# A change to a kernel

A Trainium2 kernel in raw Bass for eight cores. Each change is traced through the code before it is run; then its result is given, and at the end why.

## The inputs

From the reference program:

~~~python
kernel_name = 'mk_recurrent_d1_jaxref_1024_746985'
def setup_inputs(seed: int = 0):
    np.random.seed(seed)
    _w = jnp.asarray
    def _L0_attn_setup():
        import jax, jax.numpy as jnp
        import numpy as np
        N, B, C = (288, 64, 1024)
        H = 16
        P_PER_TASK = 4
        NUM_TASKS = 7
        def _prompt_mask(n, p, num_tasks, dtype):
            P = (num_tasks + 1) * p
            r = jnp.arange(n)[:, None]
            c = jnp.arange(n)[None, :]
            blocked = (c < P) & ~((r < P) & (r >= c // p * p))
            return jnp.where(blocked, -jnp.inf, 0.0).astype(dtype)
        key = jax.random.key(seed)
        k1, k2, k3 = jax.random.split(key, 3)
        x = jax.random.normal(k1, (N, B, C), dtype=jnp.float32)
        Wqkv = jax.random.normal(k2, (3 * C, C), dtype=jnp.float32) * 0.02
        bqkv = jnp.zeros((3 * C,), dtype=jnp.float32)
        Wproj = jax.random.normal(k3, (C, C), dtype=jnp.float32) * 0.02
        bproj = jnp.zeros((C,), dtype=jnp.float32)
        return {'x': x, 'Wqkv': Wqkv, 'bqkv': bqkv, 'Wproj': Wproj, 'bproj': bproj}
    _L0_attn_in = _L0_attn_setup()
    def _L0_ffn_setup():
        import jax, jax.numpy as jnp
        import numpy as np
        B, S, D_IN, D_OUT, N_COMP = (4, 2048, 1024, 1024, 8)
        key = jax.random.key(seed)
        kx, ksw, kcw = jax.random.split(key, 3)
        sel_lim = (6.0 / (D_IN + D_OUT * N_COMP)) ** 0.5
        comp_lim = (6.0 / (D_OUT + D_IN)) ** 0.5
        return {'x': jax.random.normal(kx, (B, S, D_IN), dtype=jnp.float32), 'sel_w': jax.random.uniform(ksw, (D_OUT * N_COMP, D_IN), minval=-sel_lim, maxval=sel_lim, dtype=jnp.float32), 'sel_b': jnp.zeros((D_OUT * N_COMP,), dtype=jnp.float32), 'comp_w': jax.random.uniform(kcw, (N_COMP, D_OUT, D_IN), minval=-comp_lim, maxval=comp_lim, dtype=jnp.float32), 'comp_b': jnp.zeros((N_COMP, D_OUT), dtype=jnp.float32)}
    _L0_ffn_in = _L0_ffn_setup()
    _d = {
        "L0_attn_x": _L0_attn_in["x"],
        "L0_attn_Wqkv": _L0_attn_in["Wqkv"],
        "L0_attn_bqkv": _L0_attn_in["bqkv"],
        "L0_attn_Wproj": _L0_attn_in["Wproj"],
        "L0_attn_bproj": _L0_attn_in["bproj"],
        "L0_ffn_sel_w": _L0_ffn_in["sel_w"],
        "L0_ffn_sel_b": _L0_ffn_in["sel_b"],
        "L0_ffn_comp_w": _L0_ffn_in["comp_w"],
        "L0_ffn_comp_b": _L0_ffn_in["comp_b"],
    }
    _x0 = _d["L0_attn_x"]
    _d["L0_attn_x"] = jax.random.normal(jax.random.fold_in(jax.random.key(seed), 1), (4, 4096, 1024), dtype=_x0.dtype)
    del _x0
    return _d
~~~

## The kernel

This version passes the check below.

~~~python
import numpy as np
from contextlib import ExitStack
import concourse.bass as bass
import concourse.mybir as mybir
from concourse.bass_utils import run_bass_kernel_spmd
F32 = mybir.dt.float32
BF16 = mybir.dt.bfloat16
U16 = mybir.dt.uint16
AF = mybir.ActivationFunctionType
ALU = mybir.AluOpType
AX = mybir.AxisListType
NCORES = 8
NSEQ = 4
IBC = 512
NT = 16
CM = 1024
KC = 8
NC = 8
HD = 64
SCALE = float(HD) ** -0.5
NCOMP = 8
NXT = 7
NRING = 8
NQKV = 96
NH = 128
NPIECE = 24 + 2 * 64 + 8
def half_of(h):
    return h // 16, (h // 2) % 8, h % 2
def cmp_steps(h):
    oc, w, half = half_of(h)
    return oc * 14 + (w - 1) * 2 + half + 1
def av_unit(h):
    j = (h - 6) // 3
    return j if h >= 6 and h % 3 == 0 and j < 32 else None
def proj_after(h):
    if h == NH - 1:
        return [5, 6, 7]
    return [(h - 107) // 4] if h >= 107 and (h - 107) % 4 == 0 else []
def group_order():
    groups = []
    for h in range(NH):
        groups += [("s", h), ("c", h)]
        for oc in proj_after(h):
            groups += [("p", 2 * oc), ("p", 2 * oc + 1)]
    return groups
def piece_order():
    pieces = [("q", i) for i in range(24)]
    for kind, at in group_order():
        if at % 2 == 0:
            pieces.append((kind, at // 2))
    return pieces
GROUPS = group_order()
PIECES = piece_order()
GROUP_AT = {g: i for i, g in enumerate(GROUPS)}
PIECE_AT = {g: i for i, g in enumerate(PIECES)}
def gate_at(h):
    g = h - 18
    if g < 0 or g % 16 > 1:
        return None
    return g // 16, g % 16
def qkv_unit(c, comp, tb):
    if c < 2:
        return tb * 6 + c * 3 + comp
    return 24 + (c - 2) * 12 + comp * 4 + tb
def build_program():
    nc = bass.Bass("TRN2", target_bir_lowering=False)
    x_h = nc.dram_tensor("x", [NSEQ, IBC, CM], F32, kind="ExternalInput").ap()
    w_h = nc.dram_tensor("w", [NPIECE, 128, 1024], F32, kind="ExternalInput").ap()
    xf_h = nc.dram_tensor("xf", [NC, 128, 2048], F32, kind="ExternalInput").ap()
    bt_h = nc.dram_tensor("btab", [128, 160], F32, kind="ExternalInput").ap()
    aw_h = nc.dram_tensor("awgt", [2, 2, 16, NSEQ, IBC], BF16, kind="Internal").ap()
    out_h = nc.dram_tensor("out", [NC, 128, 2048], F32, kind="ExternalOutput").ap()
    es0 = ExitStack()
    es_q = ExitStack()
    es_g = ExitStack()
    es_x = ExitStack()
    es_r = ExitStack()
    def sb(es, name, shape, dt):
        return es.enter_context(nc.sbuf_tensor(name, shape, dt))
    xnT = sb(es0, "xnT", [128, KC, 2048], BF16)
    ring = sb(es0, "ring", [128, NRING, KC, 128], BF16)
    Mx = sb(es0, "Mx", [128, 2, 1024], F32)
    Cb = sb(es0, "Cb", [128, 2, 1024], BF16)
    mask = sb(es0, "mask", [128, 2, 1024], U16)
    Aw = sb(es0, "Aw", [128, 1024], BF16)
    smd = sb(es0, "smd", [128, 1024], F32)
    smm = sb(es0, "smm", [128, 256], F32)
    smz = sb(es0, "smz", [128, 256], F32)
    smr = sb(es0, "smr", [128, 256], F32)
    abuf = sb(es0, "abuf", [128, 2, 2048], BF16)
    P2 = sb(es0, "P2", [128, 2048], BF16)
    T1 = sb(es0, "T1", [128, 1024], F32)
    ident = sb(es0, "ident", [128, 128], BF16)
    Zr = sb(es0, "Zr", [128, 62], BF16)
    bt = sb(es0, "bt", [128, 160], F32)
    eps_t = sb(es0, "eps_t", [128, 1], F32)
    bn6 = sb(es0, "bn6", [128, 2, 12], F32)
    mv = sb(es0, "mv", [128, NT, 2], F32)
    std = sb(es0, "std", [128, NT], F32)
    rstd = sb(es0, "rstd", [128, NT], F32)
    nmr = sb(es0, "nmr", [128, NT], F32)
    vA = sb(es0, "vA", [128, NC + 1, 2048], BF16)
    vT = vA[:, 1:NC + 1, :]
    attnT = vA[:, 0:NC, :]
    qk = sb(es_q, "qk", [128, 3, 2, 2048], BF16)
    prod = sb(es_q, "prod", [128, 2, 2048], BF16)
    es_q.close()
    Fg = sb(es_g, "Fg", [128, NC, 2, 1024], BF16)
    xt = sb(es_x, "xt", [128, NXT, CM], F32)
    xnb = sb(es_x, "xnb", [128, 2, CM], BF16)
    es_x.close()
    xre = sb(es_r, "xre", [128, 8, 1024], F32)
    es_r.close()
    es_g.close()
    outs = abuf[:].rearrange("p a f -> p (a f)").bitcast(F32).rearrange("p (a f) -> p a f", a=2)
    psum = [es0.enter_context(nc.psum_tensor(f"slot{i}", [128, 1024], F32)) for i in range(3)]
    aux = es0.enter_context(nc.psum_tensor("aux", [128, 1024], F32))
    def qkv_bank(u):
        return psum[(u % 6) // 2][:, (u % 2) * 512:(u % 2) * 512 + 512]
    def slot(kind, at):
        return psum[GROUP_AT[kind, at] % 3]
    def aux_bank(i):
        return aux[:, (i % 2) * 512:(i % 2) * 512 + 512]
    def sem(name):
        return es0.enter_context(nc.semaphore(name))
    const_ok = sem("const_ok")
    aw_out = sem("aw_out")
    ab_in = [sem("ab_in0"), sem("ab_in1")]
    bt_in = sem("bt_in")
    x_in = [sem(f"x_in{i}") for i in range(NXT)]
    stat_ok = sem("stat_ok")
    var_ok = sem("var_ok")
    std_ok = sem("std_ok")
    rsq_ok = sem("rsq_ok")
    rs_ok = sem("rs_ok")
    xn_ok = sem("xn_ok")
    tr_pe = sem("tr_pe")
    tr_out = sem("tr_out")
    w_in = [sem(f"w_in{i}") for i in range(NRING)]
    qkv_pe = sem("qkv_pe")
    qkv_out = sem("qkv_out")
    prod_ok = sem("prod_ok")
    sc_pe = sem("sc_pe")
    sm_step = sem("sm_step")
    dif_ok = sem("dif_ok")
    exp_ok = sem("exp_ok")
    a_ok = sem("a_ok")
    s_pe = sem("s_pe")
    c_pe = sem("c_pe")
    s0_out = sem("s0_out")
    c_out = sem("c_out")
    mask_ok = sem("mask_ok")
    max_ok = sem("max_ok")
    cp_ok = sem("cp_ok")
    p2_ok = sem("p2_ok")
    t1_ok = sem("t1_ok")
    av_ok = sem("av_ok")
    xr_in = [sem(f"xr_in{i}") for i in range(8)]
    fg_ok = sem("fg_ok")
    proj_pe = sem("proj_pe")
    gate_ok = sem("gate_ok")
    out_ok = sem("out_ok")
    o_done = [sem("o_done0"), sem("o_done1")]
    def rows_of(t):
        return t // 4, slice((t % 4) * 128, (t % 4) * 128 + 128)
    def sync_program(e):
        for t in range(NT):
            nn, rows = rows_of(t)
            if t >= NXT:
                e.wait_ge(xn_ok, t - NXT + 1)
            e.dma_start(out=xt[:, t % NXT, :], in_=x_h[nn, rows, :]).then_inc(x_in[t % NXT], 16)
            if t == 3:
                e.dma_start(out=bt[:], in_=bt_h).then_inc(bt_in, 16)
        e.wait_ge(tr_pe, NT)
        for p in range(8):
            load_rows(e, p)
        e.wait_ge(a_ok, 1)
        for bq in range(4):
            for n2 in range(2):
                e.dma_start(out=aw_h[n2, :, :, :, bq * 128:bq * 128 + 128].rearrange("a h m b -> (a h) m b"),
                            in_=Aw[bq * 32:bq * 32 + 32, n2 * 512:n2 * 512 + 512].rearrange("p (m b) -> p m b", m=NSEQ)
                            ).then_inc(aw_out, 16)
        e.wait_ge(aw_out, 128)
        for j in range(32):
            c, n = j // 4, j % 4
            if j >= 2:
                e.wait_ge(p2_ok, j - 1)
            for hh in range(2):
                e.dma_start(out=abuf[hh * 64:hh * 64 + 64, j % 2, :],
                            in_=aw_h[n // 2, n % 2, 2 * c + hh].rearrange("m b -> (m b)").unsqueeze(0).broadcast_to(
                                (64, 2048))).then_inc(ab_in[j % 2], 16)
        for p in range(14):
            store_rows(e, p)
            if p < 8:
                load_rows(e, p + 8)
        store_rows(e, 14)
        store_rows(e, 15)
        e.wait_ge(o_done[0], 16 * 8)
        e.wait_ge(o_done[1], 16 * 8)
    def load_rows(e, p):
        e.dma_start(out=xre[:, p % 8, :],
                    in_=xf_h[p // 2, :, (p % 2) * 1024:(p % 2) * 1024 + 1024]).then_inc(xr_in[p % 8], 16)
    def store_rows(e, p):
        e.wait_ge(out_ok, p + 1)
        e.dma_start(out=out_h[p // 2, :, (p % 2) * 1024:(p % 2) * 1024 + 1024],
                    in_=outs[:, p % 2, :]).then_inc(o_done[p % 2], 16)
    def tensor_program(e):
        def weight(i):
            return ring[:, i % NRING]
        def weight_wait(i):
            e.wait_ge(w_in[i % NRING], 16 * (i // NRING + 1))
        def tile_transposes(t):
            e.wait_ge(xn_ok, t + 1)
            if t >= 2:
                e.wait_ge(tr_out, t - 1)
            bank = aux_bank(t).bitcast(BF16)
            for k in range(KC):
                tr = e.transpose(bank[:, k * 128:(k + 1) * 128], xnb[:, t % 2, k * 128:(k + 1) * 128], ident[:])
            tr.then_inc(tr_pe, 1)
        def qkv_matmuls(c, comp, tb):
            u, i = qkv_unit(c, comp, tb), c * 3 + comp
            if u >= 6:
                e.wait_ge(qkv_out, u - 5)
            for k in range(KC):
                mm = e.matmul(qkv_bank(u), weight(i)[:, k, :], xnT[:, k, tb * 512:(tb + 1) * 512],
                              start=(k == 0), stop=(k == KC - 1))
            mm.then_inc(qkv_pe, 1)
        def score_matmuls(j):
            c, n = j // 4, j % 4
            e.wait_ge(prod_ok, j + 1)
            pj = prod[:, j % 2, :].rearrange("p (m b) -> p m b", m=NSEQ)
            row = (n % 2) * 16 + 2 * c
            for bq in range(4):
                mm = e.matmul(aux[bq * 32:bq * 32 + 32, (n // 2) * 512:(n // 2) * 512 + 512],
                              Zr[:, 30 - row:62 - row], pj[:, :, bq * 128:bq * 128 + 128],
                              start=(c == 0 and n % 2 == 0), stop=(c == NC - 1 and n % 2 == 1))
            mm.then_inc(sc_pe, 1)
        def slot_wait(kind, at):
            g = GROUP_AT[kind, at] - 3
            if g < 0:
                return
            kind, at = GROUPS[g]
            if kind == "c":
                e.wait_ge(c_out, at + 1)
            elif kind == "p":
                e.wait_ge(gate_ok, at + 1)
            elif half_of(at)[1] == 0:
                e.wait_ge(s0_out, half_of(at)[0] * 2 + at % 2 + 1)
            else:
                e.wait_ge(max_ok, cmp_steps(at))
        def half_matmuls(kind, at, rows):
            i = PIECE_AT[kind, at // 2]
            if at % 2 == 0:
                weight_wait(i)
            slot_wait(kind, at)
            ps = slot(kind, at)
            for q in range(2):
                tok = (at % 2) * 1024 + q * 512
                for k in range(KC):
                    mm = e.matmul(ps[:, q * 512:(q + 1) * 512], weight(i)[:, k, :], rows[:, k, tok:tok + 512],
                                  start=(k == 0), stop=(k == KC - 1))
            return mm
        e.wait_ge(const_ok, 6)
        for t in range(4):
            tile_transposes(t)
        for tb in range(4):
            e.wait_ge(tr_out, 4 * tb + 4)
            for i in range(6):
                if tb == 0:
                    weight_wait(i)
                qkv_matmuls(i // 3, i % 3, tb)
                if tb < 3 and i in (1, 2, 4, 5):
                    tile_transposes(4 * tb + 4 + (1, 2, 4, 5).index(i))
        for c in range(2, NC):
            for comp in range(3):
                weight_wait(c * 3 + comp)
                for tb in range(4):
                    qkv_matmuls(c, comp, tb)
                    at = comp * 4 + tb
                    if c == 2 and at % 3 == 2:
                        score_matmuls(2 * (at // 3))
                        score_matmuls(2 * (at // 3) + 1)
                    elif at % 3 == 2:
                        score_matmuls((c - 1) * 4 + at // 3)
        e.wait_ge(qkv_out, NQKV)
        for h in range(NH):
            half_matmuls("s", h, xnT).then_inc(s_pe, 1)
            if h == 0:
                score_matmuls(28)
                score_matmuls(29)
            half_matmuls("c", h, xnT).then_inc(c_pe, 1)
            if h == 0:
                score_matmuls(30)
                score_matmuls(31)
            for oc in proj_after(h):
                if oc == 0:
                    e.wait_ge(av_ok, 32)
                for half in range(2):
                    half_matmuls("p", 2 * oc + half, attnT).then_inc(proj_pe, 1)
    def scalar_program(e):
        def square_root(t):
            e.wait_ge(var_ok, t + 1)
            e.activation(std[:, t:t + 1], mv[:, t, 1:2], AF.Sqrt, bias=eps_t[:]).then_inc(std_ok, 1)
        def normalize(t):
            e.wait_ge(rs_ok, t + 1)
            if t >= 2:
                e.wait_ge(tr_pe, t - 1)
            e.activation(xnb[:, t % 2, :], xt[:, t % NXT, :], AF.Identity, scale=rstd[:, t:t + 1],
                         bias=nmr[:, t:t + 1]).then_inc(xn_ok, 1)
        def qkv_evict(c, comp, tb):
            u = qkv_unit(c, comp, tb)
            e.wait_ge(qkv_pe, u + 1)
            if comp < 2 and c >= 3:
                e.wait_ge(prod_ok, (c - 2) * 4)
            dst = vT[:, c, tb * 512:(tb + 1) * 512] if comp == 2 else qk[:, c % 3, comp, tb * 512:(tb + 1) * 512]
            e.activation(dst, qkv_bank(u), AF.Identity, bias=bt[:, c * 3 + comp:c * 3 + comp + 1]).then_inc(qkv_out, 1)
        def ffn_evict(h):
            oc, w, half = half_of(h)
            if w == 0:
                e.wait_ge(s_pe, h + 1)
                if oc:
                    e.wait_ge(max_ok, cmp_steps(h - 2))
                col = 24 + oc * 8
                e.activation(Mx[:, half, :], slot("s", h)[:], AF.Identity,
                             bias=bt[:, col:col + 1]).then_inc(s0_out, 1)
                dst = Fg[:, oc, half, :]
            else:
                if cmp_steps(h) > 2:
                    e.wait_ge(cp_ok, cmp_steps(h) - 2)
                dst = Cb[:, cmp_steps(h) % 2, :]
            e.wait_ge(c_pe, h + 1)
            col = 88 + oc * 8 + w
            e.activation(dst, slot("c", h)[:], AF.Identity, bias=bt[:, col:col + 1]).then_inc(c_out, 1)
        def gate(oc, half):
            e.wait_ge(cp_ok, oc * 14 + 12 + half + 1)
            e.activation(Fg[:, oc, half, :], Fg[:, oc, half, :], AF.Silu).then_inc(fg_ok, 1)
        e.wait_ge(const_ok, 6)
        square_root(0)
        for t in range(4):
            square_root(t + 1)
            normalize(t)
        e.wait_ge(bt_in, 16)
        for tb in range(4):
            for i in range(6):
                if tb < 3 and i in (0, 1, 3, 4):
                    t = 4 * tb + 4 + (0, 1, 3, 4).index(i)
                    if t + 1 < NT:
                        square_root(t + 1)
                    normalize(t)
                qkv_evict(i // 3, i % 3, tb)
        for c in range(2, NC):
            for comp in range(3):
                for tb in range(4):
                    qkv_evict(c, comp, tb)
        for h in range(NH):
            ffn_evict(h)
            if h == 1:
                e.wait_ge(dif_ok, 1)
                e.activation(smd[:], smd[:], AF.Exp, scale=SCALE).then_inc(exp_ok, 1)
            if gate_at(h):
                gate(*gate_at(h))
        gate(7, 0)
        gate(7, 1)
    def vector_program(e):
        def statistics(t):
            b = bn6[:, t % 2, :]
            e.wait_ge(x_in[t % NXT], 16 * (t // NXT + 1))
            if t >= 2:
                e.wait_ge(var_ok, t - 1)
            e.bn_stats(b[:, 0:6], xt[:, t % NXT, 0:512]).then_inc(stat_ok, 1)
            e.bn_stats(b[:, 6:12], xt[:, t % NXT, 512:1024]).then_inc(stat_ok, 1)
            e.wait_ge(stat_ok, 2 * t + 2)
            e.bn_aggr(mv[:, t, :], b).then_inc(var_ok, 1)
        def inverse_root(t):
            e.wait_ge(std_ok, t + 1)
            e.reciprocal(rstd[:, t:t + 1], std[:, t:t + 1]).then_inc(rsq_ok, 1)
            e.wait_ge(rsq_ok, t + 1)
            e.scalar_tensor_tensor(out=nmr[:, t:t + 1], in0=mv[:, t, 0:1], scalar=-1.0, in1=rstd[:, t:t + 1],
                                   op0=ALU.mult, op1=ALU.mult).then_inc(rs_ok, 1)
        def tile_evict(t):
            e.wait_ge(tr_pe, t + 1)
            e.tensor_copy(out=xnT[:, :, t * 128:(t + 1) * 128],
                          in_=aux_bank(t).bitcast(BF16).rearrange("p (k b) -> p k b", k=KC)).then_inc(tr_out, 1)
        def products(j):
            c, n = j // 4, j % 4
            e.wait_ge(qkv_out, qkv_unit(c, 1, 3) + 1)
            if j >= 2:
                e.wait_ge(sc_pe, j - 1)
            q_n = qk[:, c % 3, 0, n * 512:(n + 1) * 512].unsqueeze(1).broadcast_to((128, NSEQ, 512))
            e.tensor_tensor(out=prod[:, j % 2, :].rearrange("p (m b) -> p m b", m=NSEQ),
                            in0=qk[:, c % 3, 1, :].rearrange("p (m b) -> p m b", m=NSEQ),
                            in1=q_n, op=ALU.mult).then_inc(prod_ok, 1)
        def by_m(tile):
            return tile[:].rearrange("p (a m b) -> p a m b", a=2, m=NSEQ)
        def by_b(tile):
            return tile[:].rearrange("p (a m b) -> p a b m", a=2, m=NSEQ)
        def over_m(tile):
            return tile[:].rearrange("p (a b) -> p a b", a=2).unsqueeze(2).broadcast_to((128, 2, NSEQ, 128))
        def softmax_head():
            e.wait_ge(sc_pe, 32)
            e.tensor_reduce(out=smm[:], in_=by_b(aux), axis=AX.X, op=ALU.max).then_inc(sm_step, 1)
            e.wait_ge(sm_step, 1)
            e.tensor_tensor(out=by_m(smd), in0=by_m(aux), in1=over_m(smm), op=ALU.subtract).then_inc(dif_ok, 1)
        def softmax_tail():
            e.wait_ge(exp_ok, 1)
            e.tensor_reduce(out=smz[:], in_=by_b(smd), axis=AX.X, op=ALU.add).then_inc(sm_step, 1)
            e.wait_ge(sm_step, 2)
            e.reciprocal(smr[:], smz[:]).then_inc(sm_step, 1)
            e.wait_ge(sm_step, 3)
            e.tensor_tensor(out=by_m(Aw), in0=by_m(smd), in1=over_m(smr), op=ALU.mult).then_inc(a_ok, 1)
        def compare(h):
            oc, w, half = half_of(h)
            n = cmp_steps(h)
            ps = slot("s", h)
            col = 24 + oc * 8 + w
            e.wait_ge(s_pe, h + 1)
            if w == 1:
                e.wait_ge(s0_out, oc * 2 + half + 1)
            else:
                e.wait_ge(max_ok, n - 2)
            if n > 2:
                e.wait_ge(cp_ok, n - 2)
            e.scalar_tensor_tensor(out=mask[:, n % 2, :], in0=ps[:], scalar=bt[:, col:col + 1], in1=Mx[:, half, :],
                                   op0=ALU.add, op1=ALU.is_gt).then_inc(mask_ok, 1)
            e.wait_ge(mask_ok, n)
            e.scalar_tensor_tensor(out=Mx[:, half, :], in0=ps[:], scalar=bt[:, col:col + 1], in1=Mx[:, half, :],
                                   op0=ALU.add, op1=ALU.max).then_inc(max_ok, 1)
        def choose(h):
            oc, w, half = half_of(h)
            n = cmp_steps(h)
            e.wait_ge(c_out, h + 1)
            e.wait_ge(mask_ok, n)
            if n > 2:
                e.wait_ge(cp_ok, n - 2)
            e.copy_predicated(out=Fg[:, oc, half, :], mask=mask[:, n % 2, :],
                              data=Cb[:, n % 2, :]).then_inc(cp_ok, 1)
        def weigh_values(j):
            c, n = j // 4, j % 4
            e.wait_ge(ab_in[j % 2], 32 * (j // 2 + 1))
            if j:
                e.wait_ge(t1_ok, j)
            e.tensor_tensor(out=P2[:], in0=abuf[:, j % 2, :], in1=vT[:, c, :], op=ALU.mult).then_inc(p2_ok, 1)
            e.wait_ge(p2_ok, j + 1)
            if j:
                e.wait_ge(av_ok, j)
            e.tensor_tensor(out=T1[:], in0=P2[:, 0:1024], in1=P2[:, 1024:2048], op=ALU.add).then_inc(t1_ok, 1)
            e.wait_ge(t1_ok, j + 1)
            e.tensor_tensor(out=attnT[:, c, n * 512:(n + 1) * 512], in0=T1[:, 0:512], in1=T1[:, 512:1024],
                            op=ALU.add).then_inc(av_ok, 1)
        def epilogue(p):
            oc, half = p // 2, p % 2
            if p >= 2:
                e.wait_ge(o_done[p % 2], 16 * (p // 2))
            e.wait_ge(proj_pe, p + 1)
            e.wait_ge(fg_ok, p + 1)
            e.scalar_tensor_tensor(out=outs[:, p % 2, :], in0=slot("p", p)[:], scalar=bt[:, 152 + oc:153 + oc],
                                   in1=Fg[:, oc, half, :], op0=ALU.add, op1=ALU.mult).then_inc(gate_ok, 1)
            e.wait_ge(gate_ok, p + 1)
            e.wait_ge(xr_in[p % 8], 16 * (p // 8 + 1))
            e.tensor_tensor(out=outs[:, p % 2, :], in0=outs[:, p % 2, :], in1=xre[:, p % 8, :],
                            op=ALU.add).then_inc(out_ok, 1)
        for step in range(NT + 3):
            if step < NT:
                statistics(step)
            if 1 <= step <= NT:
                inverse_root(step - 1)
            if step >= 3:
                tile_evict(step - 3)
        e.wait_ge(bt_in, 16)
        for j in range(32):
            products(j)
        softmax_head()
        softmax_tail()
        for h in range(NH):
            oc, w, half = half_of(h)
            if w:
                compare(h)
            if av_unit(h) is not None:
                weigh_values(av_unit(h))
            if w:
                choose(h)
            for oc in proj_after(h):
                epilogue(2 * oc)
                epilogue(2 * oc + 1)
    def gpsimd_program(e):
        e.memset(eps_t[:], 1e-5).then_inc(const_ok, 1)
        e.memset(ident[:], 0.0).then_inc(const_ok, 1)
        e.memset(Zr[:], 0.0).then_inc(const_ok, 1)
        e.wait_ge(const_ok, 3)
        e.affine_select(out=ident[:], in_=ident[:], compare_op=ALU.not_equal, fill=1.0, base=0,
                        pattern=[[-1, 128]], channel_multiplier=1).then_inc(const_ok, 1)
        e.wait_ge(const_ok, 4)
        e.memset(Zr[0:64, 30:31], 1.0).then_inc(const_ok, 1)
        e.wait_ge(const_ok, 5)
        e.memset(Zr[64:128, 31:32], 1.0).then_inc(const_ok, 1)
        e.wait_ge(x_in[2], 16)
        for i in range(NPIECE):
            if i >= NRING:
                j = i - NRING
                if j < 24:
                    e.wait_ge(qkv_pe, qkv_unit(j // 3, j % 3, 3) + 1)
                else:
                    kind, at = PIECES[j]
                    e.wait_ge({"s": s_pe, "c": c_pe, "p": proj_pe}[kind], 2 * at + 2)
            e.dma_start(out=ring[:, i % NRING].rearrange("p k o -> p (k o)"),
                        in_=w_h[i]).then_inc(w_in[i % NRING], 16)
    with nc.Block() as block:
        block.sync(sync_program)
        block.tensor(tensor_program)
        block.scalar(scalar_program)
        block.vector(vector_program)
        block.gpsimd(gpsimd_program)
    es0.close()
    return nc
def _prep_inputs(L0_attn_x, L0_attn_Wqkv, L0_attn_bqkv, L0_attn_Wproj,
                 L0_attn_bproj, L0_ffn_sel_w, L0_ffn_sel_b, L0_ffn_comp_w,
                 L0_ffn_comp_b):
    f32 = np.float32
    def stationary(rows):
        return rows.T.reshape(KC, 128, 128).transpose(1, 0, 2).reshape(128, 1024)
    wqkv = np.asarray(L0_attn_Wqkv, dtype=f32).reshape(3, NC, 128, CM)
    sel = np.asarray(L0_ffn_sel_w, dtype=f32).reshape(NC, 128, NCOMP, CM)
    cmp_ = np.asarray(L0_ffn_comp_w, dtype=f32).reshape(NCOMP, NC, 128, CM)
    wproj = np.asarray(L0_attn_Wproj, dtype=f32).reshape(NC, 128, CM)
    w = []
    for kind, at in PIECES:
        if kind == "q":
            w.append(stationary(wqkv[at % 3, at // 3]))
        elif kind == "s":
            w.append(stationary(sel[at // 8, :, at % 8]))
        elif kind == "c":
            w.append(stationary(cmp_[at % 8, at // 8]))
        else:
            w.append(stationary(wproj[at]))
    w = np.ascontiguousarray(np.stack(w))
    bqkv = np.asarray(L0_attn_bqkv, dtype=f32).reshape(3, NC, 128).transpose(2, 1, 0).reshape(128, 24)
    bsel = np.asarray(L0_ffn_sel_b, dtype=f32).reshape(NC, 128, NCOMP).transpose(1, 0, 2).reshape(128, 64)
    bcmp = np.asarray(L0_ffn_comp_b, dtype=f32).reshape(NCOMP, NC, 128).transpose(2, 1, 0).reshape(128, 64)
    bproj = np.asarray(L0_attn_bproj, dtype=f32).reshape(NC, 128).T
    bt = np.ascontiguousarray(np.concatenate([bqkv, bsel, bcmp, bproj], axis=1))
    x = np.asarray(L0_attn_x, dtype=f32)
    in_maps = []
    for c in range(NCORES):
        xc = np.ascontiguousarray(x[:, c * IBC:(c + 1) * IBC, :])
        xf = np.ascontiguousarray(xc.reshape(NSEQ * IBC, CM).T.reshape(NC, 128, NSEQ * IBC))
        in_maps.append(dict(x=xc, xf=xf, w=w, btab=bt))
    return in_maps
def tokens_first(o):
    return np.ascontiguousarray(np.asarray(o).reshape(CM, NSEQ, IBC).transpose(1, 2, 0))
def kernel(**inputs):
    in_maps = _prep_inputs(**inputs)
    nc = build_program()
    res = run_bass_kernel_spmd(nc, in_maps, core_ids=list(range(NCORES)))
    return np.concatenate([tokens_first(r["out"]) for r in res.results], axis=1)
~~~

## The check

Each version is built for the chip and then run in the instruction-level simulator with its race detector on. The run must end, and the outputs must be finite and agree with the reference within bounds. A version can fail by a data race, a semaphore race, a deadlock, NaN or inf, wrong values, a read of memory that it has not written, or a refusal by the build. The simulator fills memory that was never written with NaN and refuses most reads of bytes that still belong to an earlier tile. The race detector takes semaphore waits and drains, with what follows from them, as order. Queue order serves between TensorE's matmuls and transposes, except in the row-tile case below; on another engine it does not order a compute instruction's write after an earlier compute instruction's read, whatever the distance. It also counts as data races, when nothing orders them, two engines on one PSUM bank and 32-partition quadrant, reads included; two matmuls from different row tiles of one tiling mode into one bank and quadrant; and two Pool instructions in which different Q7 cores both read or both write the same 16 partitions, the cores being counted from each operand's start partition. A wait on an engine's compute instruction covers its earlier compute instructions. Most reads of SBUF or PSUM bytes last written under another tensor's name are refused, padding included.

## Change 1, to the kernel above

~~~diff
--- before.py
+++ after.py
@@ -36,6 +36,7 @@
     if h == NH - 1:
         return [5, 6, 7]
     return [(h - 107) // 4] if h >= 107 and (h - 107) % 4 == 0 else []
+LAST_PARTS = [(0, 512), (512, 256), (768, 256)]
 def group_order():
     groups = []
     for h in range(NH):
@@ -119,6 +120,8 @@
         return psum[(u % 6) // 2][:, (u % 2) * 512:(u % 2) * 512 + 512]
     def slot(kind, at):
         return psum[GROUP_AT[kind, at] % 3]
+    def last_part(at, n):
+        return slot("p", 13)[:, 0:n] if at == 768 else slot("p", 15)[:, at:at + n]
     def aux_bank(i):
         return aux[:, (i % 2) * 512:(i % 2) * 512 + 512]
     def sem(name):
@@ -194,9 +197,11 @@
             if p < 8:
                 load_rows(e, p + 8)
         store_rows(e, 14)
-        store_rows(e, 15)
+        for i, (at, n) in enumerate(LAST_PARTS):
+            e.wait_ge(out_ok, 16 + i)
+            e.dma_start(out=out_h[7, :, 1024 + at:1024 + at + n], in_=outs[:, 1, at:at + n]).then_inc(o_done[1], 16)
         e.wait_ge(o_done[0], 16 * 8)
-        e.wait_ge(o_done[1], 16 * 8)
+        e.wait_ge(o_done[1], 16 * (7 + len(LAST_PARTS)))
     def load_rows(e, p):
         e.dma_start(out=xre[:, p % 8, :],
                     in_=xf_h[p // 2, :, (p % 2) * 1024:(p % 2) * 1024 + 1024]).then_inc(xr_in[p % 8], 16)
@@ -260,6 +265,17 @@
                     mm = e.matmul(ps[:, q * 512:(q + 1) * 512], weight(i)[:, k, :], rows[:, k, tok:tok + 512],
                                   start=(k == 0), stop=(k == KC - 1))
             return mm
+        def last_matmuls():
+            i = PIECE_AT["p", NC - 1]
+            slot_wait("p", 15)
+            for at, n in LAST_PARTS:
+                if at == 768:
+                    e.wait_ge(gate_ok, 14)
+                ps = last_part(at, n)
+                for k in range(KC):
+                    mm = e.matmul(ps, weight(i)[:, k, :], attnT[:, k, 1024 + at:1024 + at + n],
+                                  start=(k == 0), stop=(k == KC - 1))
+                mm.then_inc(proj_pe, 1)
         e.wait_ge(const_ok, 6)
         for t in range(4):
             tile_transposes(t)
@@ -295,8 +311,10 @@
             for oc in proj_after(h):
                 if oc == 0:
                     e.wait_ge(av_ok, 32)
-                for half in range(2):
-                    half_matmuls("p", 2 * oc + half, attnT).then_inc(proj_pe, 1)
+                half_matmuls("p", 2 * oc, attnT).then_inc(proj_pe, 1)
+                if oc < NC - 1:
+                    half_matmuls("p", 2 * oc + 1, attnT).then_inc(proj_pe, 1)
+        last_matmuls()
     def scalar_program(e):
         def square_root(t):
             e.wait_ge(var_ok, t + 1)
@@ -459,6 +477,18 @@
             e.wait_ge(xr_in[p % 8], 16 * (p // 8 + 1))
             e.tensor_tensor(out=outs[:, p % 2, :], in0=outs[:, p % 2, :], in1=xre[:, p % 8, :],
                             op=ALU.add).then_inc(out_ok, 1)
+        def last_epilogue():
+            e.wait_ge(o_done[1], 16 * 7)
+            e.wait_ge(fg_ok, 16)
+            e.wait_ge(xr_in[7], 32)
+            for i, (at, n) in enumerate(LAST_PARTS):
+                e.wait_ge(proj_pe, 16 + i)
+                e.scalar_tensor_tensor(out=outs[:, 1, at:at + n], in0=last_part(at, n),
+                                       scalar=bt[:, 159:160], in1=Fg[:, NC - 1, 1, at:at + n],
+                                       op0=ALU.add, op1=ALU.mult).then_inc(gate_ok, 1)
+                e.wait_ge(gate_ok, 16 + i)
+                e.tensor_tensor(out=outs[:, 1, at:at + n], in0=outs[:, 1, at:at + n], in1=xre[:, 7, at:at + n],
+                                op=ALU.add).then_inc(out_ok, 1)
         for step in range(NT + 3):
             if step < NT:
                 statistics(step)
@@ -481,7 +511,9 @@
                 choose(h)
             for oc in proj_after(h):
                 epilogue(2 * oc)
-                epilogue(2 * oc + 1)
+                if oc < NC - 1:
+                    epilogue(2 * oc + 1)
+        last_epilogue()
     def gpsimd_program(e):
         e.memset(eps_t[:], 1e-5).then_inc(const_ok, 1)
         e.memset(ident[:], 0.0).then_inc(const_ok, 1)
~~~

### Trace

1. The diff, hunk by hunk.
- `LAST_PARTS = [(0, 512), (512, 256), (768, 256)]`: a new constant of three column ranges.
- `last_part`: PSUM views in the slots of groups ("p", 15) and ("p", 13).
- `sync_program`: `store_rows(e, 15)` becomes three stores on `o_done[1]`, gated on `out_ok` 16, 17, 18. The final wait becomes 16 * 10.
- `last_matmuls`: three chains on `proj_pe`, with a wait on `gate_ok` 14.
- Projection loop: oc 7 now issues only p14, and `last_matmuls()` follows the h loop.
- `last_epilogue`: replaces `epilogue(15)`, touching `outs[:, 1]`, `Fg`, `xre[:, 7]`, `gate_ok` and `out_ok`.
- Vector loop: oc 7 skips `epilogue(15)`, and `last_epilogue()` follows the loop.

2. Which PSUM banks do the parts use? `group_order` gives 256 s/c groups and 16 p groups, 272 in all. h = 127 ends the list: s127 at 264, c127 at 265, then p10 to p15 at 266 to 271. Modulo 3, p12 is slot 1, p13 is slot 2, p14 is slot 0 and p15 is slot 1.
Each slot is [128, 1024] F32, 4 KiB, so two banks. Part 0 is psum[1] columns 0:512, its first bank. Part 1 is psum[1] 512:768, its second bank. Part 2 takes the `at == 768` branch: psum[2] 0:256, the first bank of slot 2. Three parts, three different banks, and no chain crosses a bank. The `start` of one part therefore cannot clear another part's written-bits; the Trainium skill's PSUM page gives the cleared region as one 2 KiB bank by the quadrants written.

3. Can TensorE write a bank that Vector is still reading? Before part 0, `slot_wait("p", 15)` computes g = 271 - 3 = 268, which is ("p", 12), so it waits `gate_ok` >= 13. Epilogue p raises `gate_ok` to p + 1 on the very instruction that reads the slot, so 13 means the read of p12 from psum[1] has completed. That covers both banks of slot 1.
Part 2 enters psum[2], last filled by p13. `if at == 768: e.wait_ge(gate_ok, 14)` is met by the read of epilogue 13. Meanwhile Vector may be in epilogue 14 (psum[0]) or reading part 0 or 1 (psum[1]). While part 1 is written in bank 1 of slot 1, part 0 is read in bank 0. While part 2 is written, the reads are in slot 0 or slot 1. No bank is shared by a writer and a reader, which is exactly what the split into slot 2 achieves.
ScalarE's last PSUM read is c127 in psum[1]; p12 waited `c_out` >= 128 before it overwrote that slot.

4. Operands of the matmuls. The old p15 used tok = 1024 + q * 512. The new moving slices are `attnT[:, k, 1024 + at:1024 + at + n]`: 1024:1536, 1536:1792, 1792:2048, which tile the same range. Output widths 512, 256, 256 match. The weight is `PIECE_AT["p", 7]` = 159, ring index 7; its `weight_wait` ran in p14, whose `at % 2 == 0`, earlier on the same engine. Is the ring entry overwritten between? The list ends at 159, so nothing reloads it. `attnT` is complete since `av_ok` >= 32 at oc 0.

5. `proj_pe` counts. p0 to p14 give 15, and the parts give 16, 17, 18. `last_epilogue` waits `16 + i`: 16, 17, 18, each met after that part's chain. The increments all come from TensorE, where matmuls complete in program order. GpSimd's reload waits reach j = 151 at most; that piece precedes p4 (152), so the largest p wait is p3's 8. The changed tail does not touch it.

6. `gate_ok` and `out_ok` on Vector. After epilogue 14 both stand at 15. Trip i = 0: the first op raises `gate_ok` to 16, the wait asks 16, the add raises `out_ok` to 16. Trip 1 gives 17, trip 2 gives 18. The read-after-write through `outs[:, 1, at:at + n]` is closed by `e.wait_ge(gate_ok, 16 + i)`. Neighbouring trips use disjoint columns. The scalar is `bt[:, 159:160]`, equal to 152 + 7. One PSUM input per instruction, with `Fg` in SBUF, is legal for Vector, and the add takes two SBUF inputs that both start at partition 0.

7. Other inputs of `last_epilogue`. `fg_ok` 16: `gate_at` yields g // 16 from 0 to 6 with two halves, 14 gates, and gate(7, 0) and gate(7, 1) make 16. `xr_in[7]` 32: load 7 in the prologue and load 15 after store 7, two loads. Before `load_rows(e, 15)`, `store_rows(e, 7)` waited `out_ok` 8, so the earlier contents of `xre[:, 7]` had been read. The bytes are the ones the old epilogue 15 read.

8. Does `outs[:, 1]` get overwritten while store 13 reads it? `e.wait_ge(o_done[1], 16 * 7)` needs 112, and stores 1, 3, ..., 13 are seven. Could one of the new stores supply part of that count? Each requires `out_ok` >= 16, which follows this wait, so only the seven can. That closes the semaphore-race question too.

9. The three last stores share `o_done[1]` in flight, a case the Trainium skill's DMA page warns about for intermediate counts. No wait uses an intermediate count: the only later one is 16 * (7 + 3) = 160, the full total. Each store waits for its own `out_ok` value, so it reads finished columns. The destinations 1024:1536, 1536:1792, 1792:2048 of `out_h[7]` are disjoint and complete the row. `o_done[0]` still gets eight stores, p = 0 to 14 even, 128.

10. Could the new order lock up? TensorE after p14 needs `gate_ok` 13 and then 14, which are epilogues 12 and 13 and depend on `proj_pe` 13 and 14, already issued. Epilogue 14 needs `proj_pe` 15 and `o_done[0]` 112, from stores 0 to 12. `last_epilogue` needs store 13, issued by sync in its loop on `out_ok` 14. Sync then waits 15, 16, 17, 18, each produced without waiting on a later store. Every dependency points backward.

11. Weighing. Counts, slices, banks and aliases agree everywhere. The riskiest new access is part 2's write into psum[2], the slot of p13, closed by `e.wait_ge(gate_ok, 14)`. Next is the reuse of `outs[:, 1]`, closed by the wait for 112. Values are the same sums over the same tokens. The forecast is that the version passes.

Verdict before the run: it passes the check (chance of passing: 95 in 100).

### Result

The version passed the check. It also gave the right result on a Trainium2 chip.

## Why change 1 passed

A near version failed with a data race:

~~~text
PsumBankConflict: PSUM bank conflict (core 0): DVE READ(slot1) and the earlier PE WRITE(slot1) both use PSUM bank 3, partitions 0-31, and nothing orders them: the earlier instruction is PE instruction #5384 and engine DVE is only synchronized with PE instructions through #5376.
Prior Instruction I-6204 :  PE Matmult out=[dt.float32@slot1_set+768:[[1024, 128], [1, 256]]] in=[dt.bfloat16@vA_set+16128:[[18432, 128], [1, 256]], dt.bfloat16@ring_set+8064:[[8192, 128], [1, 128]]] start_tensor_calc=False stop_tensor_calc=True tile_size=(128, 128) tile_position=(0, 0)  update:S[proj_pe]++1
[cut]
~~~

From that version to this one:

~~~diff
--- before.py
+++ after.py
@@ -121,4 +121,6 @@
     def slot(kind, at):
         return psum[GROUP_AT[kind, at] % 3]
+    def last_part(at, n):
+        return slot("p", 13)[:, 0:n] if at == 768 else slot("p", 15)[:, at:at + n]
     def aux_bank(i):
         return aux[:, (i % 2) * 512:(i % 2) * 512 + 512]
@@ -267,8 +269,10 @@
             i = PIECE_AT["p", NC - 1]
             slot_wait("p", 15)
-            ps = slot("p", 15)
             for at, n in LAST_PARTS:
+                if at == 768:
+                    e.wait_ge(gate_ok, 14)
+                ps = last_part(at, n)
                 for k in range(KC):
-                    mm = e.matmul(ps[:, at:at + n], weight(i)[:, k, :], attnT[:, k, 1024 + at:1024 + at + n],
+                    mm = e.matmul(ps, weight(i)[:, k, :], attnT[:, k, 1024 + at:1024 + at + n],
                                   start=(k == 0), stop=(k == KC - 1))
                 mm.then_inc(proj_pe, 1)
@@ -480,5 +484,5 @@
             for i, (at, n) in enumerate(LAST_PARTS):
                 e.wait_ge(proj_pe, 16 + i)
-                e.scalar_tensor_tensor(out=outs[:, 1, at:at + n], in0=slot("p", 15)[:, at:at + n],
+                e.scalar_tensor_tensor(out=outs[:, 1, at:at + n], in0=last_part(at, n),
                                        scalar=bt[:, 159:160], in1=Fg[:, NC - 1, 1, at:at + n],
                                        op0=ALU.add, op1=ALU.mult).then_inc(gate_ok, 1)
~~~

The riskiest place is part 2, columns 768:1024. Parts 1 and 2 would both fit the second bank of slot 1, since 512:768 and 768:1024 share one 512-column bank. Vector may read part 1 once `proj_pe` reaches 17, while TensorE, which waits for nothing there, goes on to part 2.

The near version did that with `ps[:, at:at + n]` in `slot("p", 15)`. Its message names a write at `slot1_set+768` of 256 columns, bank 3, by PE #5384, with DVE synchronized only through #5376. The gap is 8, one KC = 8 chain: #5384 ends part 2, so #5376 ends part 1, and DVE had waited for `proj_pe` 17 but not 18. The only DVE read of that bank between those two waits is part 1's, though the message's lines for it are cut off. Disjoint columns do not help: the check counts two engines on one bank and quadrant, and the Trainium skill's PSUM page says the hardware raises a collision by bank and quadrant, not by address.

Here `last_part` sends `at == 768` to `slot("p", 13)[:, 0:n]`. Group 269 is slot 2, group 271 slot 1, so the three parts have three banks. The old reader of slot 2 is epilogue 13, and `e.wait_ge(gate_ok, 14)` holds part 2 until its PSUM read is complete. Both the read and the matmul go through `last_part`, so they agree.

The trace in hindsight. Steps 2 and 3 decided it: the first places the parts in three banks, the second closes the reuse of slot 2 with `gate_ok` 14. Recounted: s127 is group 264, p12 to p15 are 268 to 271, piece 152 is p4, `fg_ok` is 14 + 2 = 16, and `o_done[1]` ends at 16 * 10 = 160. The pass settles, for the simulator, the shared `o_done[1]` of step 9 and the ordering of step 10; the chip run gave right values too. No step rested on left-out lines.

To carry over. When one accumulation is split into parts so that Vector can read an early part while TensorE fills a later one, map each part to its PSUM bank: parts in flight together on the same quadrants need different banks, and a borrowed bank needs a wait on its previous reader.
